# A change to a kernel

A Trainium2 kernel in Tile for eight cores. Each change is traced through the code before it is run; then its result is given, and at the end why.

## The inputs

From the reference program:

~~~python
kernel_name = 'mk_sandwich_d1_jaxref_r4_a225a8'
_drawn_inputs = setup_float32
def setup_float32(seed: int=0):
    np.random.seed(seed)
    _w = jnp.asarray
    def _L0_attn_setup():
        import jax, jax.numpy as jnp
        import numpy as np
        import math
        B, N, D, H = (8, 1024, 256, 16)
        DH = D // H
        key = jax.random.key(0)
        k1, k2, k3, k4 = jax.random.split(key, 4)
        s = 1.0 / math.sqrt(D)
        return {'x': jax.random.normal(k1, (B, N, D), dtype=jnp.float32), 'Wqk': jax.random.normal(k2, (D, D), dtype=jnp.float32) * s, 'Wv': jax.random.normal(k3, (D, D), dtype=jnp.float32) * s, 'Wo': jax.random.normal(k4, (D, D), dtype=jnp.float32) * s, 'tau': jnp.ones((H, 1, 1), dtype=jnp.float32)}
    _L0_attn_in = _L0_attn_setup()
    def _L0_ffn_setup():
        import jax, jax.numpy as jnp
        import numpy as np
        import math
        D_MODEL = 256
        D_FF = 1024
        NUM_EXPERTS = 8
        NUM_SHARED = 1
        E_ROUTED = NUM_EXPERTS - NUM_SHARED
        TOP_K = 2
        CAP_FACTOR = 1.25
        B, S = (4, 512)
        T = B * S
        CAPACITY = math.ceil(CAP_FACTOR * T * TOP_K / E_ROUTED)
        SHARED_SCALE = 1.0
        def _layernorm(x, g, b, eps=1e-05):
            mu = jnp.mean(x, axis=-1, keepdims=True)
            var = jnp.mean((x - mu) ** 2, axis=-1, keepdims=True)
            return (x - mu) * jax.lax.rsqrt(var + eps) * g + b
        key = jax.random.key(0)
        ks = jax.random.split(key, 10)
        s = 0.02
        return {'x': jax.random.normal(ks[0], (B, S, D_MODEL), dtype=jnp.float32), 'ln_g': jnp.ones((D_MODEL,), jnp.float32), 'ln_b': jnp.zeros((D_MODEL,), jnp.float32), 'Wr': jax.random.normal(ks[1], (D_MODEL, E_ROUTED), jnp.float32) * s, 'W1': jax.random.normal(ks[2], (E_ROUTED, D_MODEL, D_FF), jnp.float32) * s, 'W3': jax.random.normal(ks[3], (E_ROUTED, D_MODEL, D_FF), jnp.float32) * s, 'W2': jax.random.normal(ks[4], (E_ROUTED, D_FF, D_MODEL), jnp.float32) * s, 'W1s': jax.random.normal(ks[5], (D_MODEL, D_FF), jnp.float32) * s, 'W3s': jax.random.normal(ks[6], (D_MODEL, D_FF), jnp.float32) * s, 'W2s': jax.random.normal(ks[7], (D_FF, D_MODEL), jnp.float32) * s}
    _L0_ffn_in = _L0_ffn_setup()
    _d = {'L0_attn_x': _L0_attn_in['x'], 'L0_attn_Wqk': _L0_attn_in['Wqk'], 'L0_attn_Wv': _L0_attn_in['Wv'], 'L0_attn_Wo': _L0_attn_in['Wo'], 'L0_attn_tau': _L0_attn_in['tau'], 'L0_ffn_ln_g': _L0_ffn_in['ln_g'], 'L0_ffn_ln_b': _L0_ffn_in['ln_b'], 'L0_ffn_Wr': _L0_ffn_in['Wr'], 'L0_ffn_W1': _L0_ffn_in['W1'], 'L0_ffn_W3': _L0_ffn_in['W3'], 'L0_ffn_W2': _L0_ffn_in['W2'], 'L0_ffn_W1s': _L0_ffn_in['W1s'], 'L0_ffn_W3s': _L0_ffn_in['W3s'], 'L0_ffn_W2s': _L0_ffn_in['W2s']}
    _x0 = _d['L0_attn_x']
    _d['L0_attn_x'] = jax.random.normal(jax.random.fold_in(jax.random.key(0), 1), (4, 2048, 256), dtype=_x0.dtype)
    del _x0
    return _d
def setup_float32(seed=0):
    import zlib
    import numpy as np
    out = dict(_drawn_inputs(seed))
    spreads = {'L0_attn_tau': (1.0, 0.2), 'L0_ffn_ln_g': (1.0, 0.2), 'L0_ffn_ln_b': (0.0, 0.1)}
    factors = {}
    for name, (base, spread) in spreads.items():
        noise = np.random.default_rng([zlib.crc32(name.encode()), seed]).standard_normal(out[name].shape)
        drawn = base * np.exp(spread * noise) if base else spread * noise
        out[name] = jnp.asarray(drawn.astype(out[name].dtype))
    for name, factor in factors.items():
        out[name] = (out[name] * factor).astype(out[name].dtype)
    return out
def setup_inputs():
    return {k: jnp.asarray(v).astype(jnp.bfloat16) for k, v in setup_float32(0).items()}
~~~

## The kernel

This version passes the check below.

~~~python
import math
import numpy as np
import ml_dtypes
from concourse import mybir, bass
from concourse.libnrt import PhysicalAddress, get_dma_mask_from_physical, logical_to_physical_core_id
from concourse.kernels.custom_comms.operand import DstId, remote_transfer
BF = mybir.dt.bfloat16
F32 = mybir.dt.float32
ALU = mybir.AluOpType
ACT = mybir.ActivationFunctionType
AX = mybir.AxisListType
ENG = mybir.EngineType
NT = 8
E = 7
CAP = 732
EPS = 1e-5
ROW = 264
BIG = 16384
NONE = 8192
SLOTS = 128
PRE = 4
C2 = NT * E
def input_shard_spec():
    return {}
def _consts():
    bf = ml_dtypes.bfloat16
    I = np.eye(128, dtype=np.float32)
    J = np.ones((128, 128), np.float32)
    p = np.arange(128)
    tri = np.triu(J, 1)
    W = np.zeros((8, 128, 8, 128), np.float32)
    for pid in range(8):
        for r in range(8):
            W[pid, :, r] = tri - J + (I if r < pid else 0.0)
    cb = np.concatenate([I, -J / 256, I - J / 256, -J / 256, tri, J, p[:, None] // 16 == p[None, :] // 16, -BIG * I, tri - J + 1025 * I, -8 * J], axis=1).astype(bf)
    same = 0.5 * (p[:, None] // 16 == p[None, :] // 16).astype(np.float32)
    mask8 = (p[:, None] // 16 == np.arange(8)[None, :]).astype(np.float32)
    d16 = (p[:, None] % 16 == np.arange(16)[None, :]).astype(np.float32)
    rank = np.broadcast_to(np.arange(E, 0, -1, dtype=np.float32), (128, E))
    eps = np.broadcast_to(np.array([EPS, EPS * EPS, -0.5, -0.5], np.float32), (128, 4))
    cf = np.concatenate([same, mask8, d16, rank, eps, p[:, None] + 1.0], axis=1).astype(np.float32)
    return W.astype(bf).reshape(8, 128, 1024), cb, cf
def kernel(tc, ins, outs):
    nc = tc.nc
    V, G, A_, PE = nc.vector, nc.gpsimd, nc.scalar, nc.tensor
    x = ins["L0_attn_x"]
    out = outs[0]
    Wd, cbd, cfd = _consts()
    Wd = nc.inline_tensor(Wd, name="prefix_w")
    cbd = nc.inline_tensor(cbd, name="const_bf")
    cfd = nc.inline_tensor(cfd, name="const_f")
    A_.preload_act_table_set("natural_log_exp_and_others")
    pid = nc.sync.partition_id()
    xv = x.rearrange("b n d -> (b n) d").rearrange("(j p r) d -> p j (r d)", p=128, r=8)
    outv = out.rearrange("b n d -> (b n) d").rearrange("(j p r) d -> j p r d", p=128, r=8)
    def after(inst, prev):
        if prev is not None:
            tc.add_manual_dep(inst.ins, prev.ins.name, mybir.DependencyInfo(mybir.DependencyClass.Sync, mybir.DependencyReason.DATA), reason="order")
    with tc.sbuf_pool(name="const", bufs=1) as cp, tc.sbuf_pool(name="rot", bufs=2) as rot, tc.psum_pool(name="ps", bufs=7) as pp, tc.psum_pool(name="pw", bufs=1) as pw:
        def T(shape, dt, name):
            return cp.tile(shape, dt, name=name)
        def PS(shape, dt=F32):
            n = 1
            for s in shape[1:]:
                n *= s
            t = pp.tile([128, 512 if dt == F32 else 1024], dt, name="ps" if dt == F32 else "psb", tag="ps", uniquify=True)
            v = t[:, 0:n]
            if len(shape) == 3:
                v = v.rearrange("p (a b) -> p a b", a=shape[1])
            elif len(shape) == 4:
                v = v.rearrange("p (a b c) -> p a b c", a=shape[1], b=shape[2])
            return v
        wp_cm = tc.sbuf_pool(name="wexp", bufs=4)
        wp = wp_cm.__enter__()
        fr_cm = tc.sbuf_pool(name="front", bufs=1)
        fr = fr_cm.__enter__()
        def F(shape, dt, name):
            return fr.tile(shape, dt, name=name)
        xt = T([128, NT, 256], BF, "xt")
        for g in range(4):
            nc.sync.dma_start(out=xt[:, 2 * g:2 * g + 2, :], in_=xv[:, 2 * g:2 * g + 2, bass.ds(pid * 256, 256)])
        cb = T([128, 1280], BF, "cb")
        A_.dma_start(out=cb[:], in_=cbd.ap())
        ident, _, _, _, _, ones, same16, nbig, low, n8 = (cb[:, i * 128:(i + 1) * 128] for i in range(10))
        cen = [cb[:, 256:512], cb[:, 128:384]]
        def wload(eng, ap, k, name, pool=None):
            t = (pool or cp).tile([128, k, ap.shape[-1]], BF, name=name)
            return t, eng.dma_start(out=t[:], in_=ap.rearrange("(k p) f -> p k f", p=128))
        wqk, _ = wload(A_, ins["L0_attn_Wqk"], 2, "wqk", fr)
        cf = T([128, 164], F32, "cf")
        A_.dma_start(out=cf[:], in_=cfd.ap())
        same = cf[:, 0:128]
        nh2 = cf[:, 161:163]
        slot1 = cf[:, 163:164]
        mask8 = cf[:, 128:136]
        d16 = cf[:, 136:152]
        tier = cf[:, 152:159]
        eps1 = cf[:, 159:160]
        eps2 = cf[:, 160:161]
        wv, _ = wload(A_, ins["L0_attn_Wv"], 2, "wv", fr)
        wo, _ = wload(A_, ins["L0_attn_Wo"], 2, "wo", fr)
        wr, _ = wload(A_, ins["L0_ffn_Wr"], 2, "wr")
        taub = T([128, 2], BF, "taub")
        tau = ins["L0_attn_tau"]
        for blk in range(2):
            G.dma_start(out=taub[:, blk:blk + 1], in_=bass.AP(tau, 8 * blk, [[1, 8], [0, 16], [1, 1]]))
        gbb = T([128, 2, 2], BF, "gbb")
        G.dma_start(out=gbb[:, 0, :], in_=ins["L0_ffn_ln_g"].rearrange("(k p) -> p k", p=128))
        G.dma_start(out=gbb[:, 1, :], in_=ins["L0_ffn_ln_b"].rearrange("(k p) -> p k", p=128))
        bB = T([128, 2, 128], BF, "bB")
        G.tensor_copy(bB[:], gbb[:, 1, :, None].to_broadcast([128, 2, 128]))
        wpre = T([128, 1024], BF, "wpre")
        nc.sync.dma_start(out=wpre[:], in_=Wd.ap()[bass.ds(pid, 1)].rearrange("o p f -> (o p) f"))
        hhx = T([128, NT, ROW], BF, "hhx")
        hh = hhx[:, :, 0:256]
        w1s, _ = wload(nc.sync, ins["L0_ffn_W1s"], 2, "w1s")
        w3s, ld = wload(nc.sync, ins["L0_ffn_W3s"], 2, "w3s")
        w2s, ld2 = wload(nc.sync, ins["L0_ffn_W2s"], 8, "w2s")
        x1 = T([128, NT, 256], F32, "x1")
        hT = T([128, 2, 1024], BF, "hT")
        oh = T([128, E, 2, NT], BF, "oh")
        lg = T([128, NT, E], F32, "lg")
        allh = T([128, 8, 2 * C2], BF, "allh")
        D = F([128, 8, 16], F32, "D")
        allD = F([128, 8, 128], F32, "allD")
        tauf = T([128, 2], F32, "tauf")
        G.tensor_scalar(tauf[:], taub[:], 2.0 / math.sqrt(2048.0), None, ALU.mult)
        mtau = T([128, 2, 8], F32, "mtau")
        G.tensor_tensor(mtau[:], mask8[:, None, :].to_broadcast([128, 2, 8]), tauf[:, :, None].to_broadcast([128, 2, 8]), ALU.mult)
        gbf = T([128, 2, 2], F32, "gbf")
        xT = F([128, 2, 1024], BF, "xT")
        qk = F([128, NT, 256], BF, "qk")
        vT = F([128, 2, 1024], BF, "vT")
        st = T([128, NT, 6], F32, "st")
        mv = T([128, NT, 2], F32, "mv")
        rs = T([128, NT], F32, "rs")
        epv = T([128, NT], F32, "epv")
        def stats(g):
            for j in (2 * g, 2 * g + 1):
                V.bn_stats(st[:, j, :], xt[:, j, :])
                V.bn_aggr(mv[:, j, :], st[:, j, :])
        def rstd(h):
            s = slice(4 * h, 4 * h + 4)
            A_.activation(rs[:, s], mv[:, s, 1], ACT.Ln, bias=eps1)
            A_.activation(rs[:, s], rs[:, s], ACT.Exp, scale=-0.5)
        def xpose(g):
            tp = PS([128, 2, 2, 128], BF)
            for j in range(2):
                for k in range(2):
                    PE.transpose(tp[:, k, j, :], xt[:, 2 * g + j, k * 128:(k + 1) * 128], ident)
            A_.copy(xT[:, :, g * 256:(g + 1) * 256].rearrange("p k (j t) -> p k j t", j=2), tp)
        def centre(w, name, eng):
            wc = F([128, 2, 256], BF, name)
            ps = PS([128, 2, 256])
            for m in range(2):
                for k in range(2):
                    PE.matmul(ps[:, m, :], cen[k][:, m * 128:(m + 1) * 128], w[:, k, :], start=(k == 0), stop=(k == 1))
            eng(wc[:], ps)
            return wc
        def qproj(g):
            for j in (2 * g, 2 * g + 1):
                q = PS([128, 256])
                for k in range(2):
                    PE.matmul(q, xT[:, k, j * 128:(j + 1) * 128], wqc[:, k, :], start=(k == 0), stop=(k == 1))
                if j in (1, 3):
                    V.tensor_scalar(qk[:, j, :], q, rs[:, j:j + 1], None, ALU.mult)
                else:
                    A_.activation(qk[:, j, :], q, ACT.Copy, scale=rs[:, j:j + 1])
        prs = {}
        def gram(g):
            dt = PS([128, 2, 128])
            for blk in range(2):
                for t in range(2):
                    c = qk[:, 2 * g + t, blk * 128:(blk + 1) * 128]
                    PE.matmul(dt[:, blk, :], c, c, start=(t == 0), stop=(t == 1))
            prs[g] = rot.tile([128, 2, 8, 16], F32, name="prod")
            V.tensor_tensor(prs[g][:], dt.rearrange("p b (h e) -> p b h e", h=8),
                            mtau[:, :, :, None].to_broadcast([128, 2, 8, 16]), ALU.mult)
        def gred(g):
            V.tensor_reduce(D[:, 2 * g:2 * g + 2, :], prs[g][:].rearrange("p b h e -> p b e h"), AX.X, ALU.add)
        def warm(n):
            for _ in range(n):
                PE.matmul(wps[:], wz[:, 0:128], wz[:], start=True, stop=True)
        def xc(j):
            V.tensor_scalar(x1[:, j, :], xt[:, j, :], mv[:, j, 0:1], None, ALU.subtract)
        ms = tc.manual_schedule(engines={ENG.PE, ENG.Activation, ENG.DVE, ENG.Pool})
        ms.__enter__()
        wz = T([128, 512], BF, "wz")
        wps = pw.tile([128, 512], F32, name="wps")
        V.memset(wz[:], 0.0)
        warm(6)
        xr = T([128, E, ROW], BF, "xr")
        shw = T([128, NT, 256], BF, "shw")
        msk = T([128, E, 2 * NT], F32, "msk")
        msk2 = T([128, E, NT], F32, "msk2")
        for m in (msk, msk2):
            G.memset(m[:], 1.0)
            G.memset(m[:, :, 0:1], 0.0)
        G.memset(hhx[:, :, 256 + E:ROW], 0.0)
        G.memset(shw[:], 0.0)
        G.memset(xr[:], 0.0)
        tki = T([128, 1024], mybir.dt.int32, "tki")
        G.iota(tki[:], pattern=[[1, 1024]], base=-NONE, channel_multiplier=0)
        tok = T([128, 1024], F32, "tok")
        G.tensor_copy(tok[:], tki[:])
        slot = T([128, 1024], BF, "slot")
        G.tensor_copy(slot[:], slot1.to_broadcast([128, 1024]))
        wqc = centre(wqk, "wqc", A_.copy)
        for g in range(4):
            stats(g)
        xpose(0)
        xpose(1)
        rstd(0)
        xpose(2)
        qproj(0)
        xpose(3)
        rstd(1)
        qproj(1)
        gram(0)
        qproj(2)
        gram(1)
        gred(0)
        qproj(3)
        gram(2)
        gred(1)
        gram(3)
        gred(2)
        gred(3)
        G.tensor_scalar(gbf[:, 0], gbb[:, 0], (1.0 + EPS) ** -0.5, None, ALU.mult)
        G.tensor_copy(gbf[:, 1], gbb[:, 1])
        gwr = T([128, 2, E], F32, "gwr")
        for k in range(2):
            G.tensor_scalar(gwr[:, k, :], wr[:, k, :], gbf[:, 0, k:k + 1], None, ALU.mult)
        def split(src, name, n, psum=True):
            t = F([128, 2, 2, n], BF, name)
            if psum:
                f = F([128, 2, n], F32, name + "_f")
                A_.copy(f[:], src)
                src = f[:]
            G.tensor_copy(t[:, 0], src)
            G.tensor_tensor(t[:, 1], src, t[:, 0], ALU.subtract)
            return t
        gws = split(gwr[:], "gws", E, False)
        G.tensor_scalar(epv[:], mv[:, :, 1], EPS, EPS * EPS, ALU.mult, ALU.add)
        vxe = T([128, NT], F32, "vxe")
        G.tensor_scalar(vxe[:], mv[:, :, 1], EPS * EPS / (1.0 + EPS), None, ALU.add)
        with tc.collective(replica_groups=[list(range(8))], shared_outs=[allD[:]], sems=1) as cc:
            (recv,) = cc.sems
            cc.remote_dma_broadcast_einops(allD[:], D[:].rearrange("p a e -> p (a e)"), remote_sem=recv, repeat="R p f -> S p R f")
            for j in range(NT):
                xc(j)
            wvc = centre(wv, "wvc", A_.copy)
            woT = F([128, 2, 256], BF, "woT")
            tp = PS([128, 2, 256], BF)
            for dk in range(2):
                for ck in range(2):
                    PE.transpose(tp[:, dk, ck * 128:(ck + 1) * 128], wo[:, ck, dk * 128:(dk + 1) * 128], ident)
            A_.copy(woT[:], tp)
            ps = PS([128, 2, E])
            for m in range(2):
                for i in range(4):
                    PE.matmul(ps[:, m, :], cen[i % 2][:, m * 128:(m + 1) * 128], gws[:, i // 2, i % 2, :], start=(i == 0), stop=(i == 3))
            wrc = split(ps, "wrc", E)
            for n in range(2):
                for m in range(2):
                    vp = PS([128, 512])
                    for k in range(2):
                        PE.matmul(vp, wvc[:, k, m * 128:(m + 1) * 128], xT[:, k, n * 512:(n + 1) * 512], start=(k == 0), stop=(k == 1))
                    A_.copy(vT[:, m, n * 512:(n + 1) * 512], vp)
            ps = PS([128, 2, E])
            for ck in range(2):
                for i in range(4):
                    PE.matmul(ps[:, ck, :], woT[:, i % 2, ck * 128:(ck + 1) * 128], wrc[:, i // 2, i % 2, :], start=(i == 0), stop=(i == 3))
            Z = split(ps, "Z", E)
            woc = F([128, 2, 256], BF, "woc")
            ps = PS([128, 2, 256])
            for ck in range(2):
                for k in range(2):
                    PE.matmul(ps[:, ck, :], woT[:, k, ck * 128:(ck + 1) * 128], cen[k], start=(k == 0), stop=(k == 1))
            A_.copy(woc[:], ps)
            ps = PS([128, 2, 256])
            for ck in range(2):
                for k in range(2):
                    PE.matmul(ps[:, ck, :], wv[:, k, ck * 128:(ck + 1) * 128], cen[k], start=(k == 0), stop=(k == 1))
            cc.wait_inc(recv, 16, acquire=[allD[:]])
        dot = F([128, 8, 16], F32, "dot")
        red = V.tensor_reduce(dot[:].rearrange("p a e -> p (a e)"), allD[:].rearrange("p r f -> p f r"), AX.X, ALU.add)
        wvs = split(ps, "wvs", 256)
        w1, w3, w2 = [], [], []
        hist = [red, red]
        def wexp(e):
            for lst, nm, k in ((w1, "W1", 2), (w3, "W3", 2), (w2, "W2", 8)):
                t = wp.tile([128, k, 2048 // k], BF, name=nm.lower())
                d = nc.sync.dma_start(out=t[:], in_=ins["L0_ffn_" + nm][e].rearrange("(k p) f -> p k f", p=128))
                after(d, hist[-2])
                hist.append(d)
                lst.append(t)
        for e in range(4):
            wexp(e)
        dg = F([128, 8, 16], F32, "dg")
        V.tensor_tensor(dg[:], dot[:], d16[:, None, :].to_broadcast([128, 8, 16]), ALU.mult)
        q2e = PS([128, 128])
        PE.matmul(q2e, same, dg[:].rearrange("p a e -> p (a e)"), start=True, stop=True)
        xw = PS([128, NT, E])
        for j in range(NT):
            for i in range(4):
                PE.matmul(xw[:, j, :], xT[:, i % 2, j * 128:(j + 1) * 128], wrc[:, i // 2, i % 2, :], start=(i == 0), stop=(i == 3))
        lgx = T([128, NT, E], F32, "lgx")
        A_.copy(lgx[:], xw)
        bw = PS([128, E])
        for k in range(2):
            PE.matmul(bw, bB[:, k, :], wr[:, k, :], start=(k == 0), stop=(k == 1))
        bwr = T([128, E], F32, "bwr")
        A_.copy(bwr[:], bw)
        warm(4)
        l1 = F([128, 8, 16], F32, "l1")
        V.tensor_tensor(l1[:].rearrange("p a e -> p (a e)"), dot[:].rearrange("p a e -> p (a e)"), q2e, ALU.subtract)
        mx = T([128, 8], F32, "mx")
        V.tensor_reduce(mx[:], l1[:], AX.X, ALU.max)
        V.tensor_tensor(l1[:], l1[:], mx[:, :, None].to_broadcast([128, 8, 16]), ALU.subtract)
        A_.activation(l1[:], l1[:], ACT.Exp)
        A_.preload_act_table_set("silu_and_others")
        sm = T([128, 8], F32, "sm")
        V.tensor_reduce(sm[:], l1[:], AX.X, ALU.add)
        V.reciprocal(sm[:], sm[:])
        le = F([128, 8, 16], BF, "le")
        V.tensor_tensor(le[:], l1[:], sm[:, :, None].to_broadcast([128, 8, 16]), ALU.mult)
        A = F([128, 8, 8, 16], BF, "A")
        Al = F([128, 8, 8, 16], BF, "Al")
        T1 = F([128, 4, 2, 256], BF, "T1")
        ln = F([128, 8, 16], F32, "ln")
        G.tensor_tensor(ln[:], l1[:], sm[:, :, None].to_broadcast([128, 8, 16]), ALU.mult)
        G.tensor_tensor(ln[:], ln[:], le[:], ALU.subtract)
        for g in range(4):
            G.tensor_tensor(Al[:, 2 * g:2 * g + 2], ln[:, 2 * g:2 * g + 2, None, :].to_broadcast([128, 2, 8, 16]),
                            mask8[:, None, :, None].to_broadcast([128, 2, 8, 16]), ALU.mult)
        for g in range(4):
            V.tensor_tensor(A[:, 2 * g:2 * g + 2], le[:, 2 * g:2 * g + 2, None, :].to_broadcast([128, 2, 8, 16]),
                            same16.rearrange("p (h e) -> p h e", h=8)[:, None].to_broadcast([128, 2, 8, 16]), ALU.mult)
        def mix(g):
            t1 = PS([128, 2, 256])
            for blk in range(2):
                PE.matmul(t1[:, blk, :], A[:, 2 * g + blk].rearrange("p h e -> p (h e)"), woc[:, blk, :], start=True, stop=True)
            A_.copy(T1[:, g], t1)
        ssq = T([128, NT], F32, "ssq")
        cov = T([128, NT], F32, "cov")
        rsy = T([128, NT], F32, "rsy")
        vh = T([128, NT], F32, "vh")
        rsh = T([128, NT], F32, "rsh")
        gT = T([128, 8, 1024], BF, "gT")
        def h_a(g):
            ys = []
            for t in range(2):
                j = 2 * g + t
                y = PS([128, 256])
                for k in range(2):
                    PE.matmul(y, vT[:, k, j * 128:(j + 1) * 128], T1[:, g, k, :], start=(k == 0), stop=(k == 1))
                ys.append(y)
            def sq(t):
                j = 2 * g + t
                jk = rot.tile([128, 256], BF, name="jk")
                A_.activation(jk[:], ys[t], ACT.Square, scale=1.0 / 16.0, accum_out=ssq[:, j:j + 1])
            def cv(t):
                j = 2 * g + t
                jv = rot.tile([128, 256], BF, name="jv")
                V.scalar_tensor_tensor(jv[:], ys[t], 2.0 / 256.0, xt[:, j, :], ALU.mult, ALU.mult, accum_out=cov[:, j:j + 1])
            sq(0)
            cv(1)
            sq(1)
            cv(0)
            s = slice(2 * g, 2 * g + 2)
            V.tensor_tensor(rsy[:, s], ssq[:, s], epv[:, s], ALU.add)
            G.tensor_tensor(rsy[:, s], rsy[:, s], nh2, ALU.pow)
            return ys
        def h_b(g, y):
            js = (2 * g, 2 * g + 1)
            for j in js:
                V.scalar_tensor_tensor(vh[:, j:j + 1], rsy[:, j:j + 1], ssq[:, j:j + 1], cov[:, j:j + 1], ALU.mult, ALU.add)
            V.scalar_tensor_tensor(x1[:, js[0], :], y[0], rsy[:, js[0]:js[0] + 1], x1[:, js[0], :], ALU.mult, ALU.add)
            for j in js:
                V.scalar_tensor_tensor(vh[:, j:j + 1], vh[:, j:j + 1], rsy[:, j:j + 1], vxe[:, j:j + 1], ALU.mult, ALU.add)
            G.tensor_tensor(rsh[:, 2 * g:2 * g + 2], vh[:, 2 * g:2 * g + 2], nh2, ALU.pow)
            V.scalar_tensor_tensor(x1[:, js[1], :], y[1], rsy[:, js[1]:js[1] + 1], x1[:, js[1], :], ALU.mult, ALU.add)
        def h_h(g):
            for t in range(2):
                j = 2 * g + t
                if t:
                    V.tensor_scalar(hh[:, j, :], x1[:, j, :], rsh[:, j:j + 1], None, ALU.mult)
                else:
                    A_.activation(hh[:, j, :], x1[:, j, :], ACT.Copy, scale=rsh[:, j:j + 1])
        def h_c(g):
            tp = PS([128, 2, 256], BF)
            for k in range(2):
                for t in range(2):
                    PE.transpose(tp[:, k, t * 128:(t + 1) * 128], hh[:, 2 * g + t, k * 128:(k + 1) * 128], ident)
            s = slice(g * 256, (g + 1) * 256)
            for k in range(2):
                A_.activation(hT[:, k, s], tp[:, k, :], ACT.Identity, bias=gbf[:, 1, k:k + 1], scale=gbf[:, 0, k:k + 1])
        pend = {}
        def mm(n, m):
            a = PS([128, 512])
            b = PS([128, 512])
            for w, d in ((w1s, a), (w3s, b)):
                for k in range(2):
                    PE.matmul(d, w[:, k, m * 128:(m + 1) * 128], hT[:, k, n * 512:(n + 1) * 512], start=(k == 0), stop=(k == 1))
            pend[n, m] = [a, b]
        def silu(n, m):
            sa = rot.tile([128, 512], BF, name="sa", bufs=3)
            A_.activation(sa[:], pend[n, m][0], ACT.Silu)
            pend[n, m][0] = sa
        def shv(n, m):
            sa, b = pend.pop((n, m))
            V.tensor_tensor(gT[:, m, n * 512:(n + 1) * 512], sa[:], b, ALU.mult)
        def sh(n, m):
            mm(n, m)
            silu(n, m)
        def shared(n, m):
            sh(n, m)
            shv(n, m)
        def router_t():
            ps = PS([128, 2, 4, E])
            for g in range(4):
                for blk in range(2):
                    for i, (a, z) in enumerate(((A, 0), (A, 1), (Al, 0))):
                        PE.matmul(ps[:, blk, g, :], a[:, 2 * g + blk].rearrange("p h e -> p (h e)"), Z[:, z, blk, :], start=(i == 0), stop=(i == 2))
            return ps.rearrange("p k b e -> p k (b e)")
        def router_u(TZ):
            ps = PS([128, 2, 4 * E])
            for m in range(2):
                for i, (k, a, z) in enumerate(((0, 0, 0), (1, 0, 0), (0, 0, 1), (1, 0, 1), (0, 1, 0), (1, 1, 0))):
                    PE.matmul(ps[:, m, :], wvs[:, a, k, m * 128:(m + 1) * 128], TZ[:, z, k, :], start=(i == 0), stop=(i == 5))
            return ps
        def router_x(U):
            xu = PS([128, NT, E])
            for j in range(NT):
                b = j // 2
                for i in range(4):
                    PE.matmul(xu[:, j, :], xT[:, i % 2, j * 128:(j + 1) * 128], U[:, i // 2, i % 2, b * E:(b + 1) * E], start=(i == 0), stop=(i == 3))
            return xu
        bc = lambda v: v[:, :, None].to_broadcast([128, NT, E])
        ys = {}
        mix(0)
        mix(1)
        warm(2)
        ys[0] = h_a(0)
        mix(2)
        warm(2)
        ys[1] = h_a(1)
        mix(3)
        warm(2)
        h_b(0, ys[0])
        ys[2] = h_a(2)
        TZ = split(router_t(), "TZ", 4 * E)
        h_h(0)
        h_b(1, ys[1])
        ys[3] = h_a(3)
        h_c(0)
        h_h(1)
        h_b(2, ys[2])
        U = split(router_u(TZ), "U", 4 * E)
        h_c(1)
        h_h(2)
        h_b(3, ys[3])
        h_c(2)
        h_h(3)
        mm(0, 0)
        silu(0, 0)
        xu = router_x(U)
        h_c(3)
        mm(0, 1)
        shv(0, 0)
        V.tensor_tensor(lg[:], xu, bc(rsy), ALU.mult)
        silu(0, 1)
        V.tensor_tensor(lg[:], lg[:], lgx[:], ALU.add)
        shv(0, 1)
        V.tensor_tensor(lg[:], lg[:], bc(rsh), ALU.mult)
        V.tensor_tensor(lg[:], lg[:], bwr[:, None, :].to_broadcast([128, NT, E]), ALU.add)
        fr_cm.__exit__(None, None, None)
        lt_cm = tc.sbuf_pool(name="late", bufs=1)
        lt = lt_cm.__enter__()
        m1 = T([128, NT], F32, "m1")
        m2 = T([128, NT], F32, "m2")
        tt = T([128, NT, E], F32, "tt")
        tb = T([128, NT], F32, "tb")
        l2 = T([128, NT, E], F32, "l2")
        pje = lambda v: v.rearrange("p e j -> p j e")
        def top(src, mx, o):
            yield V.tensor_reduce(mx[:], src[:], AX.X, ALU.max)
            yield V.tensor_tensor(tt[:], src[:], bc(mx), ALU.is_equal)
            yield V.tensor_tensor(tt[:], tt[:], tier[:, None, :].to_broadcast([128, NT, E]), ALU.mult)
            yield V.tensor_reduce(tb[:], tt[:], AX.X, ALU.max)
            yield V.tensor_tensor(pje(o), tt[:], bc(tb), ALU.is_equal)
        def choose():
            yield from top(lg, m1, oh[:, :, 0, :])
            yield V.scalar_tensor_tensor(l2[:], pje(oh[:, :, 0, :]), -1e30, lg[:], ALU.mult, ALU.add)
            yield from top(l2, m2, oh[:, :, 1, :])
        ch = choose()
        for m in range(2, 6):
            shared(0, m)
            next(ch)
            next(ch)
        sh(0, 6)
        for _ in ch:
            pass
        shv(0, 6)
        with tc.collective(replica_groups=[list(range(8))], shared_outs=[allh[:]], sems=1) as cc:
            (recv,) = cc.sems
            cc.remote_dma_broadcast_einops(allh[:], oh[:].rearrange("p e c j -> p (e c j)"), remote_sem=recv, repeat="R p f -> S p R f")
            cc.wait_inc(recv, 16, acquire=[allh[:]])
        g1 = T([128, NT], F32, "g1")
        g2 = T([128, NT], F32, "g2")
        ga = T([128, NT, E], F32, "ga")
        gb = T([128, NT, E], F32, "gb")
        gate = hhx[:, :, 256:256 + E]
        G.tensor_tensor(g1[:], m1[:], m2[:], ALU.subtract)
        A_.activation(g1[:], g1[:], ACT.Tanh, scale=0.5)
        G.tensor_scalar(g2[:], g1[:], -0.5, 0.5, ALU.mult, ALU.add)
        G.tensor_scalar(g1[:], g1[:], 0.5, 0.5, ALU.mult, ALU.add)
        G.tensor_tensor(ga[:], pje(oh[:, :, 0, :]), bc(g1), ALU.mult)
        G.tensor_tensor(gb[:], pje(oh[:, :, 1, :]), bc(g2), ALU.mult)
        G.tensor_tensor(gate, ga[:], gb[:], ALU.add)
        hrow = nc.dram_tensor("hrow", [1024, ROW], BF).ap()
        G.dma_start(out=hrow.rearrange("(j p) c -> p j c", p=128), in_=hhx[:])
        shared(0, 7)
        shared(1, 0)
        sh(1, 1)
        P = PS([128, 2 * C2])
        tot = PS([128, 2 * C2])
        PE.matmul(P, nbig, oh[:].rearrange("p e c j -> p (e c j)"), start=True, stop=False)
        for r in range(8):
            PE.matmul(tot, ones, allh[:, r, :], start=(r == 0), stop=(r == 7))
        for r in range(8):
            PE.matmul(P, wpre[:, r * 128:(r + 1) * 128], allh[:, r, :], start=False, stop=(r == 7))
        inc = T([128, 2 * C2], F32, "inc")
        V.tensor_tensor_scan(inc[:], msk[:].rearrange("p e j -> p (e j)"), tot, 0.0, ALU.mult, ALU.subtract)
        K = T([128, E, 2, NT], BF, "K")
        V.scalar_tensor_tensor(K[:].rearrange("p e c j -> p (e c j)"), P, float(BIG - CAP), inc[:], ALU.add, ALU.is_lt)
        shv(1, 1)
        sh(1, 2)
        P2 = PS([128, E, NT])
        t2 = PS([128, E, NT])
        PE.matmul(P2, n8, ones[:, 0:C2].rearrange("p (e j) -> p e j", e=E), start=True, stop=False)
        for c in range(2):
            PE.matmul(t2, ones, K[:, :, c, :], start=(c == 0), stop=(c == 1))
        for c in range(2):
            PE.matmul(P2, low, K[:, :, c, :], start=False, stop=(c == 1))
        inc2 = T([128, E, NT], F32, "inc2")
        V.tensor_tensor_scan(inc2[:].rearrange("p e j -> p (e j)"), msk2[:].rearrange("p e j -> p (e j)"), t2.rearrange("p e j -> p (e j)"), 0.0, ALU.mult, ALU.add)
        scb = T([128, E, NT], BF, "scb")
        V.tensor_tensor(scb[:], P2, inc2[:], ALU.add)
        most = T([128, 1], mybir.dt.int32, "most")
        V.tensor_reduce(most[:], inc2[:, :, NT - 1], AX.X, ALU.max)
        shv(1, 2)
        sh(1, 3)
        xe = lt.tile([128, 2, E, 128], BF, name="xe")
        ye = lt.tile([128, E, 256], BF, name="ye")
        ST = lt.tile([128, E, 1024], BF, name="ST")
        rcv = lt.tile([128, NT, 8, 256], BF, name="rcv")
        idf = T([128, E, 2], F32, "idf")
        idx = T([128, E], mybir.dt.uint32, "idx")
        gs = T([128, E], F32, "gs")
        scw = {}
        scd = nc.dram_tensor("scd", [E, 1024], BF).ap()
        def spread():
            ps = PS([128, 128], BF)
            PE.transpose(ps[0:C2, :], scb[:].rearrange("p e j -> p (e j)"), ident)
            sct = T([C2, 128], BF, "sct")
            A_.copy(sct[:], ps[0:C2, :])
            nc.sync.dma_start(out=scd.rearrange("e (j p) -> (e j) p", p=128), in_=sct[:])
        def bload(e):
            scw[e] = rot.tile([128, 1024], BF, name="scw", bufs=4)
            nc.sync.dma_start(out=scw[e][:], in_=scd[e:e + 1, :].to_broadcast([128, 1024]))
        def find(e):
            jk = rot.tile([128, 1024], BF, name="jx", bufs=1)
            V.scalar_tensor_tensor(jk[:], scw[e][:], slot1, tok[:], ALU.is_equal, ALU.mult, accum_out=idf[:, e, 0:1])
            G.tensor_scalar(idx[:, e:e + 1], idf[:, e, 0:1], float(NONE), None, ALU.add)
            G.indirect_dma_start(out=xr[:, e, :], out_offset=None, in_=hrow, in_offset=bass.IndirectOffsetOnAxis(ap=idx[:, e:e + 1], axis=0),
                                 bounds_check=1023, oob_is_err=False)
        def bcast(e):
            scw[e] = rot.tile([128, 1024], BF, name="scw", bufs=4)
            for h in range(2):
                ps = PS([128, 512])
                c = slice(h * 512, h * 512 + 512)
                for j in range(4):
                    PE.matmul(ps[:, j * 128:(j + 1) * 128], scb[:, e, 4 * h + j:4 * h + j + 1].to_broadcast([128, 128]), ident, start=True, stop=True)
                jk = rot.tile([128, 1024], BF, name="jx", bufs=1)[:, c]
                V.scalar_tensor_tensor(jk, ps, slot1, tok[:, c], ALU.is_equal, ALU.mult, accum_out=idf[:, e, h:h + 1])
                A_.copy(scw[e][:, c], ps)
            G.tensor_scalar(idx[:, e:e + 1], idf[:, e, 0:1], idf[:, e, 1:2], float(NONE), ALU.add, ALU.add)
            G.indirect_dma_start(out=xr[:, e, :], out_offset=None, in_=hrow, in_offset=bass.IndirectOffsetOnAxis(ap=idx[:, e:e + 1], axis=0),
                                 bounds_check=1023, oob_is_err=False)
        def select(e):
            V.tensor_scalar(ST[:, e], scw[e][:], slot1, None, ALU.is_equal)
        def rows(e):
            tp = PS([128, 2, 128], BF)
            for k in range(2):
                PE.transpose(tp[:, k, :], xr[:, e, k * 128:(k + 1) * 128], ident)
            for k in range(2):
                A_.activation(xe[:, k, e, :], tp[:, k, :], ACT.Identity, bias=gbf[:, 1, k:k + 1], scale=gbf[:, 0, k:k + 1])
            G.tensor_copy(gs[:, e:e + 1], xr[:, e, 256 + e:257 + e])
        def shared_out(j, o, stop):
            for m in range(8):
                PE.matmul(o, gT[:, m, j * 128:(j + 1) * 128], w2s[:, m, :], start=(m == 0), stop=stop and m == 7)
        def pre(j):
            o = PS([128, 256])
            shared_out(j, o, True)
            A_.copy(shw[:, j, :], o)
        def up(e, h, ge):
            a = PS([128, 512])
            b = PS([128, 512])
            for w, d in ((w1, a), (w3, b)):
                for m in range(4):
                    for k in range(2):
                        PE.matmul(d[:, m * 128:(m + 1) * 128], w[e][:, k, (h * 4 + m) * 128:(h * 4 + m + 1) * 128], xe[:, k, e, :], start=(k == 0), stop=(k == 1))
            sa = rot.tile([128, 512], BF, name="sa", bufs=3)
            A_.activation(sa[:], a, ACT.Silu)
            V.tensor_tensor(ge[:, h * 4:h * 4 + 4, :].rearrange("p m s -> p (m s)"), sa[:], b, ALU.mult)
        def down(e, ge):
            yp = PS([128, 256])
            for m in range(8):
                PE.matmul(yp, ge[:, m, :], w2[e][:, m, :], start=(m == 0), stop=(m == 7))
            return A_.activation(ye[:, e, :], yp, ACT.Copy, scale=gs[:, e:e + 1])
        spread()
        bcast(0)
        shv(1, 3)
        for e in range(1, 4):
            bload(e)
        for m in range(4, 8):
            shared(1, m)
        select(0)
        bload(4)
        for e in (1, 2, 3):
            find(e)
            select(e)
            if e < 3:
                bload(e + 4)
        for j in range(PRE):
            if j == PRE - 1:
                rows(0)
            pre(2 * j + 1)
        over = nc.values_load(most[0:1, 0:1], min_val=0, max_val=1024) > SLOTS
        ges = {}
        for e in range(E):
            ges[e] = rot.tile([128, 8, 128], BF, name="ge")
            up(e, 0, ges[e])
            if e:
                last = down(e - 1, ges[e - 1])
            if e + 1 < E:
                rows(e + 1)
            up(e, 1, ges[e])
            if e == E - 1:
                A_.preload_act_table_set("natural_log_exp_and_others")
            if e + 4 < E:
                find(e + 4)
                select(e + 4)
            if 0 < e and e + 3 < E:
                wexp(e + 3)
        with tc.If(over):
            flat = rcv[:].rearrange("p j r d -> p (j r d)")
            A_.preload_act_table_set("silu_and_others")
            go = T([128, E, NT], F32, "go")
            goe = T([128, 1, NT], F32, "goe")
            V.tensor_scalar(go[:], scb[:], float(SLOTS), None, ALU.is_gt)
            V.tensor_tensor(go[:], go[:], gate.rearrange("p j e -> p e j"), ALU.mult)
            fw = [flat[:, i * 2048:(i + 1) * 2048].rearrange("p (k f) -> p k f", k=k) for i, k in ((0, 2), (1, 2), (2, 8))]
            fg = flat[:, 6144:14336].rearrange("p (m t) -> p m t", m=8)
            with tc.For_i(0, E, 1) as e:
                for t, nm, k in zip(fw, ("W1", "W3", "W2"), (2, 2, 8)):
                    nc.sync.dma_start(out=t, in_=ins["L0_ffn_" + nm][bass.ds(e, 1)].rearrange("o (k p) f -> p (o k) f", p=128))
                V.tensor_copy(goe[:], go[:, bass.ds(e, 1), :])
                for n in range(2):
                    for m in range(8):
                        ab = [PS([128, 512]), PS([128, 512])]
                        for w, d in zip(fw, ab):
                            for k in range(2):
                                PE.matmul(d, w[:, k, m * 128:(m + 1) * 128], hT[:, k, n * 512:(n + 1) * 512], start=(k == 0), stop=(k == 1))
                        sa = rot.tile([128, 512], BF, name="sa", bufs=3)
                        A_.activation(sa[:], ab[0], ACT.Silu)
                        V.tensor_tensor(fg[:, m, n * 512:(n + 1) * 512], sa[:], ab[1], ALU.mult)
                for j in range(NT):
                    o = PS([128, 256])
                    for m in range(8):
                        PE.matmul(o, fg[:, m, j * 128:(j + 1) * 128], fw[2][:, m, :], start=(m == 0), stop=(m == 7))
                    V.scalar_tensor_tensor(shw[:, j, :], o, goe[:, 0, j:j + 1], shw[:, j, :], ALU.mult, ALU.add)
            A_.preload_act_table_set("natural_log_exp_and_others")
        last = down(E - 1, ges[E - 1])
        recvb = [rcv[:, j] for j in range(NT)]
        sto = T([128, NT, 6], F32, "sto")
        mvo = T([128, NT, 2], F32, "mvo")
        rso = T([128, NT], F32, "rso")
        nmo = T([128, NT], F32, "nmo")
        def comb_a(j):
            c = slice(j, j + 1)
            o = PS([128, 256])
            if j % 2 == 0:
                shared_out(j, o, False)
            PE.matmul(o, ident, shw[:, j, :], start=(j % 2 == 1), stop=False)
            for e in range(E):
                PE.matmul(o, ST[:, e, j * 128:(j + 1) * 128], ye[:, e, :], start=False, stop=(e == E - 1))
            V.bn_stats(sto[:, j, :], o)
            V.bn_aggr(mvo[:, j, :], sto[:, j, :])
            A_.activation(rso[:, c], mvo[:, j, 1:2], ACT.Ln, bias=eps1)
            A_.activation(rso[:, c], rso[:, c], ACT.Exp, scale=-0.5)
            return o
        def comb_b(j, o):
            c = slice(j, j + 1)
            G.tensor_scalar(nmo[:, c], mvo[:, j, 0:1], rso[:, c], mv[:, j, 0:1], ALU.mult, ALU.subtract)
            t = rot.tile([128, 256], F32, name="t")
            V.scalar_tensor_tensor(t[:], o, rso[:, c], x1[:, j, :], ALU.mult, ALU.add)
            V.tensor_scalar(rcv[:, j, 0, :], t[:], nmo[:, c], None, ALU.subtract)
        with tc.collective(replica_groups=[list(range(8))], shared_outs=[rcv[:]], sems=NT) as cc:
            order = [1, 3, 5, 7, 0, 2, 4, 6]
            os = {order[0]: comb_a(order[0])}
            for g in range(4):
                for i in (2 * g, 2 * g + 1):
                    if i + 1 < NT:
                        os[order[i + 1]] = comb_a(order[i + 1])
                    comb_b(order[i], os.pop(order[i]))
                for arm in tc.SwitchCoreId([ENG.Pool], n=128):
                    rank = arm.logical % 8
                    ps = int(arm) % 128
                    pd = logical_to_physical_core_id(arm.logical - rank, arm.node_id_4, trn_type="TRN2")
                    mask = get_dma_mask_from_physical(ps, pd)
                    engs = [q for q in range(16) if mask >> q & 1][:8]
                    mask = sum(1 << q for q in engs)
                    pa = PhysicalAddress.from_phys(pd)
                    for j in order[2 * g:2 * g + 2] if rank else ():
                        cc.remote_dma_fused([remote_transfer(dst_ids=[DstId(rid=pa.rid, pnc=pa.pnc)], dma_engine_mask=mask,
                                                             remote_sem=cc.sems[j].sem, src=rcv[:, j, 0, :], dst=recvb[j][:, rank, :])])
                    if rank == 0:
                        if g == 0:
                            cc.wait_entry_barrier(synchronizes=[])
                        for j in order[2 * g:2 * g + 2]:
                            cc.wait_inc(cc.sems[j], 7 * len(engs), acquire=[recvb[j]])
                for j in order[2 * g:2 * g + 2]:
                    nc.sync.dma_start(out=outv[j], in_=recvb[j], cond=(pid < 1))
        ms.__exit__(None, None, None)
        lt_cm.__exit__(None, None, None)
        wp_cm.__exit__(None, None, None)
~~~

## The check

Each version is built for the chip and then run in the instruction-level simulator with its race detector on. The run must end, and the outputs must be finite and agree with the reference within bounds. A version can fail by a data race, a semaphore race, a deadlock, NaN or inf, wrong values, a read of memory that it has not written, or a refusal by the build. The simulator fills memory that was never written with NaN and refuses most reads of bytes that still belong to an earlier tile. Tile gives a tile its slot at its first write; tiles of one tag take their slots in the order in which the code first writes them, while other ready work may be reordered; a deadlock over slots is found when the kernel is built.

## Change 1, to the kernel above

~~~diff
--- before.py
+++ after.py
@@ -454,26 +454,28 @@
         h_h(0)
         h_b(1, ys[1])
         ys[3] = h_a(3)
+        U = split(router_u(TZ), "U", 4 * E)
         h_c(0)
+        warm(4)
         h_h(1)
         h_b(2, ys[2])
-        U = split(router_u(TZ), "U", 4 * E)
         h_c(1)
+        warm(1)
+        xu = router_x(U)
         h_h(2)
         h_b(3, ys[3])
-        h_c(2)
-        h_h(3)
         mm(0, 0)
         silu(0, 0)
-        xu = router_x(U)
+        h_h(3)
+        mm(0, 1)
+        V.tensor_tensor(lg[:], xu, bc(rsy), ALU.mult)
+        shv(0, 0)
+        V.tensor_tensor(lg[:], lg[:], lgx[:], ALU.add)
+        h_c(2)
+        silu(0, 1)
         h_c(3)
-        mm(0, 1)
-        shv(0, 0)
-        V.tensor_tensor(lg[:], xu, bc(rsy), ALU.mult)
-        silu(0, 1)
-        V.tensor_tensor(lg[:], lg[:], lgx[:], ALU.add)
+        V.tensor_tensor(lg[:], lg[:], bc(rsh), ALU.mult)
         shv(0, 1)
-        V.tensor_tensor(lg[:], lg[:], bc(rsh), ALU.mult)
         V.tensor_tensor(lg[:], lg[:], bwr[:, None, :].to_broadcast([128, NT, E]), ALU.add)
         fr_cm.__exit__(None, None, None)
         lt_cm = tc.sbuf_pool(name="late", bufs=1)
@@ -704,36 +706,38 @@
             return o
         def comb_b(j, o):
             c = slice(j, j + 1)
-            G.tensor_scalar(nmo[:, c], mvo[:, j, 0:1], rso[:, c], mv[:, j, 0:1], ALU.mult, ALU.subtract)
+            V.tensor_scalar(nmo[:, c], mvo[:, j, 0:1], rso[:, c], mv[:, j, 0:1], ALU.mult, ALU.subtract)
             t = rot.tile([128, 256], F32, name="t")
             V.scalar_tensor_tensor(t[:], o, rso[:, c], x1[:, j, :], ALU.mult, ALU.add)
             V.tensor_scalar(rcv[:, j, 0, :], t[:], nmo[:, c], None, ALU.subtract)
         with tc.collective(replica_groups=[list(range(8))], shared_outs=[rcv[:]], sems=NT) as cc:
             order = [1, 3, 5, 7, 0, 2, 4, 6]
-            os = {order[0]: comb_a(order[0])}
-            for g in range(4):
-                for i in (2 * g, 2 * g + 1):
-                    if i + 1 < NT:
-                        os[order[i + 1]] = comb_a(order[i + 1])
-                    comb_b(order[i], os.pop(order[i]))
+            def send(j):
                 for arm in tc.SwitchCoreId([ENG.Pool], n=128):
                     rank = arm.logical % 8
                     ps = int(arm) % 128
                     pd = logical_to_physical_core_id(arm.logical - rank, arm.node_id_4, trn_type="TRN2")
-                    mask = get_dma_mask_from_physical(ps, pd)
-                    engs = [q for q in range(16) if mask >> q & 1][:8]
-                    mask = sum(1 << q for q in engs)
+                    engs = [q for q in range(16) if get_dma_mask_from_physical(ps, pd) >> q & 1][:8]
                     pa = PhysicalAddress.from_phys(pd)
-                    for j in order[2 * g:2 * g + 2] if rank else ():
-                        cc.remote_dma_fused([remote_transfer(dst_ids=[DstId(rid=pa.rid, pnc=pa.pnc)], dma_engine_mask=mask,
+                    if rank:
+                        cc.remote_dma_fused([remote_transfer(dst_ids=[DstId(rid=pa.rid, pnc=pa.pnc)], dma_engine_mask=sum(1 << q for q in engs),
                                                              remote_sem=cc.sems[j].sem, src=rcv[:, j, 0, :], dst=recvb[j][:, rank, :])])
-                    if rank == 0:
-                        if g == 0:
+                    else:
+                        if j == order[0]:
                             cc.wait_entry_barrier(synchronizes=[])
-                        for j in order[2 * g:2 * g + 2]:
-                            cc.wait_inc(cc.sems[j], 7 * len(engs), acquire=[recvb[j]])
-                for j in order[2 * g:2 * g + 2]:
-                    nc.sync.dma_start(out=outv[j], in_=recvb[j], cond=(pid < 1))
+                        cc.wait_inc(cc.sems[j], 7 * len(engs), acquire=[recvb[j]])
+                nc.sync.dma_start(out=outv[j], in_=recvb[j], cond=(pid < 1))
+            held = None
+            for j in order:
+                o = comb_a(j)
+                if held:
+                    comb_b(*held)
+                    send(held[0])
+                held = j, o
+                if j in order[3:]:
+                    comb_b(*held)
+                    send(j)
+                    held = None
         ms.__exit__(None, None, None)
         lt_cm.__exit__(None, None, None)
         wp_cm.__exit__(None, None, None)
~~~

### Trace

1. The diff, in order.
   - `U = split(router_u(TZ), ...)` moves from after `h_b(2)` to after `h_a(3)`. It uses one `ps` slot, `U` and `U_f` in `front`, and PE, Activation and Pool.
   - `warm(4)` and `warm(1)` are added, on `wps`.
   - `router_x(U)` moves ahead of `h_h(2)`, with one `ps` slot for `xu`.
   - `mm(0, 0)` and `mm(0, 1)` move ahead of `h_c(2)` and `h_c(3)`. The `lg` multiplies and adds are interleaved differently.
   - `nmo` moves from `G.tensor_scalar` to `V.tensor_scalar`.
   - The last collective becomes one `send(j)` per tile: eight `SwitchCoreId` blocks instead of four, one output DMA after each, and a `held` variable pairing `comb_a` with `comb_b`.

2. Does the moved `U` read anything not yet written? `router_u` reads `wvs`, written after the first collective, and `TZ`, written by `split(router_t(), "TZ", 4 * E)` above. The moved `router_x` reads `U[:, i // 2, i % 2, ...]` and `xT`. Both halves of `U` are written by Pool earlier in the code. All are still inside `front`, whose exit line follows the last `lg` add. The sources are in place.

3. Could the earlier `U` make an in-order engine wait on itself? Its chain is PE `router_u`, Activation `A_.copy(f[:], src)`, Pool copy, Pool subtract. On Activation it follows `h_h(0)`; on Pool it follows the `pow` of `h_a(3)`. `h_h(0)` needs `rsh` of group 0, from `h_b(0)`. No link needs `h_b(2)` or `h_c(0)`, which are now behind it. Every edge points backwards in the code.

4. Do the seven `ps` slots suffice? Numbering from the mixes: 1 mix0, 2 mix1, 3-4 `ys[0]`, 5 mix2, 6-7 `ys[1]`, 8 mix3, 9-10 `ys[2]`, 11 `router_t`, 12-13 `ys[3]`, 14 `router_u`, 15 `h_c(0)`, 16 `h_c(1)`, 17 `xu`, 18-19 `mm(0,0)`, 20-21 `mm(0,1)`, 22 `h_c(2)`, 23 `h_c(3)`, 24-25 `shared(0,2)`.
   - Seven before tile 14 is 7, last read in `h_b(1)`, issued earlier.
   - Seven before tiles 16 and 17 are 9 and 10, read by `h_b(2)`, earlier.
   - Seven before tiles 18 to 20 are 11, 12 and 13; the last two are read by `h_b(3)`, now just before `mm(0, 0)`.
   - Seven before tiles 21 to 23 are 14, 15 and 16, each evacuated by Activation earlier.
   - Seven before tile 24 is 17, freed by `V.tensor_tensor(lg[:], xu, bc(rsy), ALU.mult)`, earlier. Seven before tiles 25 to 28 are 18 to 21, freed by `silu` and `shv` of (0,0) and (0,1).
   One live set around there is `xu`, four `mm` tiles and one transpose, six. No slot wait points forward.

5. Does `mm(0, 0)` read `hT` columns that `h_c(2)` has not filled? With n=0 it reads `hT[:, k, 0:512]`. `h_c(0)` fills 0:256 and `h_c(1)` fills 256:512, both ahead. `h_c(2)` and `h_c(3)` fill 512:768 and 768:1024, first read by `shared(1, 0)`. `mm(0, 1)` has the same n. The columns match.

6. Is `lg` still the same expression? The order is `xu * rsy`, `+ lgx`, `* rsh`, `+ bwr`. `rsy` of group 3 comes from `h_a(3)`; `rsh` of group 3 from the Pool `pow` in `h_b(3)`, ahead of the third operation. `shv(0, 0)` reads `sa`, written by `silu(0, 0)`; `shv(0, 1)` follows `silu(0, 1)`. The `sa` tag has three buffers and two are live. The arithmetic is unchanged.

7. The added `warm` calls write `wps` from `wz`, cleared at the start. `wps` has its own one-buffer pool, is read by nobody, and all writers are PE. The Trainium skill states that matmuls complete in program order, so these writes are ordered.

8. Is the new `nmo` legal on VectorE? Input `mvo[:, j, 0:1]` and pointer scalars `rso[:, c]` and `mv[:, j, 0:1]` are all F32 in SBUF. The Trainium skill asks that two `[P, 1]` scalars share a dtype; they do. The later Vector reads use `nmo` as a scalar, a same-engine read after a write, for which the skill says that a wait is often required. Tile derives that wait from the recorded write and read of `nmo[:, c]`.

9. The `held` loop by hand.
   - j=1: `comb_a(1)`, held 1.
   - j=3: `comb_a(3)`, `comb_b(1)`, `send(1)`, held 3.
   - j=5: `comb_a(5)`, `comb_b(3)`, `send(3)`, held 5.
   - j=7: `comb_a(7)`, `comb_b(5)`, `send(5)`; 7 is in `order[3:]`, so `comb_b(7)`, `send(7)`, held None.
   - j=0, 2, 4, 6: `comb_a`, `comb_b`, `send` each, held None.
   All eight tiles are normalised and sent once. At most two `o` banks and one fresh `t` are needed at a time.

10. Semaphore counts. Each of seven ranks sends tile j once with `dma_engine_mask` over at most eight engines, onto `cc.sems[j].sem`. Rank 0 waits `7 * len(engs)`, 56 for eight engines. `mask` was the sum over the same `engs`, so the mask value is identical. Each `sems[j]` has one wait and one set of increments, so tiles cannot fill each other's count.

11. Entry barrier: rank 0 calls `cc.wait_entry_barrier` only if `j == order[0]`, the first switch traced, as `g == 0` was. The other ranks send in that same first switch. How the fused send takes the barrier is not printed; its place in the first block is unchanged.

12. Can rank 0's Pool block others? It stops at `wait_inc` for tile 1 while Vector, Activation and PE go on. `comb_b` no longer needs Pool at all, so that wait holds back less than before. Other ranks wait on rank 0 only through the entry.

13. Is the output DMA ordered? `recvb[j]` is `rcv[:, j]`. Its column 0 is written by `comb_b(j)` and its other columns are acquired by `wait_inc`, both before `nc.sync.dma_start(out=outv[j], ...)`. `comb_b` of the next tile writes `rcv[:, j', 0, :]`, disjoint bytes. Ordered.

14. Weighing: no step found a fault. The riskiest new accesses are `mm(0, 0)` ahead of `h_c(2)`, closed by its `n * 512:(n + 1) * 512` slice, and the per-tile sends, closed by one semaphore per j and the 56 count. The residue is builder behaviour with eight switches. The forecast is that the version should pass.

Verdict before the run: it passes the check (chance of passing: 88 in 100).

### Result

The version passed the check.

## Why change 1 passed

A near version read memory that it had not written, or went out of bounds:

~~~text
concourse.bass_interp.WorkerFailure: Worker process crashed during simulation: 2 (exit code 1), 4 (exit code 1), 6 (exit code 1), 7 (exit code 1), 8 (exit code 1)
Worker 2 raised RuntimeError: Attempt to read data for sbuf tensor rcv_938 (id: 142) accessed memory that's potentially conflicting with
- Al_497 (line 78, id: 84)
(The other workers' errors are in this exception's `raised`, and on stderr.)
~~~

From that version to this one:

~~~diff
--- before.py
+++ after.py
@@ -713,35 +713,30 @@
         with tc.collective(replica_groups=[list(range(8))], shared_outs=[rcv[:]], sems=NT) as cc:
             order = [1, 3, 5, 7, 0, 2, 4, 6]
-            held = None
-            for g in range(4):
-                for j in order[2 * g:2 * g + 2]:
-                    o = comb_a(j)
-                    if held:
-                        comb_b(*held)
-                    held = j, o
-                    if g > 1:
-                        comb_b(*held)
-                        held = None
-                if g == 1:
-                    comb_b(*held)
-                    held = None
+            def send(j):
                 for arm in tc.SwitchCoreId([ENG.Pool], n=128):
                     rank = arm.logical % 8
                     ps = int(arm) % 128
                     pd = logical_to_physical_core_id(arm.logical - rank, arm.node_id_4, trn_type="TRN2")
-                    mask = get_dma_mask_from_physical(ps, pd)
-                    engs = [q for q in range(16) if mask >> q & 1][:8]
-                    mask = sum(1 << q for q in engs)
+                    engs = [q for q in range(16) if get_dma_mask_from_physical(ps, pd) >> q & 1][:8]
                     pa = PhysicalAddress.from_phys(pd)
-                    for j in order[2 * g:2 * g + 2] if rank else ():
-                        cc.remote_dma_fused([remote_transfer(dst_ids=[DstId(rid=pa.rid, pnc=pa.pnc)], dma_engine_mask=mask,
+                    if rank:
+                        cc.remote_dma_fused([remote_transfer(dst_ids=[DstId(rid=pa.rid, pnc=pa.pnc)], dma_engine_mask=sum(1 << q for q in engs),
                                                              remote_sem=cc.sems[j].sem, src=rcv[:, j, 0, :], dst=recvb[j][:, rank, :])])
-                    if rank == 0:
-                        if g == 0:
+                    else:
+                        if j == order[0]:
                             cc.wait_entry_barrier(synchronizes=[])
-                        for j in order[2 * g:2 * g + 2]:
-                            cc.wait_inc(cc.sems[j], 7 * len(engs), acquire=[recvb[j]])
-                for j in order[2 * g:2 * g + 2]:
-                    nc.sync.dma_start(out=outv[j], in_=recvb[j], cond=(pid < 1))
+                        cc.wait_inc(cc.sems[j], 7 * len(engs), acquire=[recvb[j]])
+                nc.sync.dma_start(out=outv[j], in_=recvb[j], cond=(pid < 1))
+            held = None
+            for j in order:
+                o = comb_a(j)
+                if held:
+                    comb_b(*held)
+                    send(held[0])
+                held = j, o
+                if j in order[3:]:
+                    comb_b(*held)
+                    send(j)
+                    held = None
         ms.__exit__(None, None, None)
         lt_cm.__exit__(None, None, None)
~~~

The easiest place to break is the source of each remote send, `src=rcv[:, j, 0, :]`. Outside the branch under `tc.If(over)`, which uses most of `rcv` as scratch, only `V.tensor_scalar(rcv[:, j, 0, :], ...)` in `comb_b(j)` writes it. Dependencies follow code order, so `comb_b(j)` must stand before the send of j.

Here it always does. In the second to fourth trips the loop runs `comb_b(*held)` and then `send(held[0])`; from the fourth trip on, for the tiles in `order[3:]`, it runs `comb_b(*held)` and then `send(j)` for the trip's own tile. Tiles 1, 3 and 5 go out one trip late, the other five in their own trip.

The near version kept the one-trip lag but sent in pairs. In g=0 it ran `comb_a(1)`, `comb_a(3)` and `comb_b(1)`, left 3 in `held`, and then sent both 1 and 3. `comb_b(3)` came only in g=1, after `comb_a(5)`. In g=1 the extra `comb_b(*held)` covered tile 7; for g > 1 nothing was held over. So only tile 3 was sent unwritten.

The message fits: a read of `rcv_938` met bytes of `Al_497`, a tile of the closed `front` pool whose space `late` may take. It names no tile index, but tile 3 is the only one that the code sends before its write. The deciding rule, that a send needs its source written earlier in the code, comes from the code together with the message.

On a chip. No chip run of this version is shown, and a pass in the simulator leaves that open.

The trace in hindsight. The forecast was right. Step 9 decided it: its hand run puts `comb_b(1)` before `send(1)`, and likewise for the other seven tiles. That is the order the near version lacked for tile 3. Step 13 repeats it for the output DMA, but step 14 does not list this order among the risks.

Step 12 is false in "It stops at `wait_inc` for tile 1", and so in "that wait holds back less than before". `cc.wait_inc` only declares the count and by default holds no engine; later accesses to `recvb[j]`, here the output DMA, wait for it.

The slot numbering and the 56 recount correctly. The six live banks are reached only if PE runs ahead of the readers: in code order `xu` and both tiles of `mm(0, 0)` are read before `h_c(2)`. Step 11 rested on unprinted send code; the pass settles that doubt and the one over eight switches, in the simulator.

To carry over. When a software-pipelined loop is regrouped around sends, list for each tile the trip that writes the source and the trip that sends it, and check that the deferred write stands before its own send in the code.
